# Three-layer interaction network over gathered embeddings followed by a top MLP

A Trainium2 kernel in raw Bass, and a series of changes to it. Each change is traced through the code, then its result is given.

The kernel processes 64 chunks of 512 columns, four chunks per 128-sample tile. Pool gathers embeddings, ACT and PE turn them into `x0stack`, and SP spreads its rows through `x0rows` into `x0rot` and `x0rep`. Each chunk walks an item list: DVE forms a product into one of eight `prod` slots, and PE contracts it into `ps_z0`, `ps_z1` or `ps_z2`; split items go through `hi` (ACT) and `lo` (DVE or Pool) first. ACT's ReLU copies produce `maps1`, `maps2` and `direct`, Pool sums `direct` into logits, and an MLP over all logits closes the kernel. Every engine runs in its own block, so counted semaphores such as `s_prod`, `s_hi` and `s_used` carry all cross-engine order.

## The inputs

The reference program's inputs, by name, type and shape:

~~~text
dense_ctx: float32 [2048, 16]
ids: int32 [2048, 39]
tbl_0: float32 [125000, 16]
tbl_1: float32 [125000, 16]
tbl_2: float32 [1250, 16]
tbl_3: float32 [125000, 16]
tbl_4: float32 [1000, 16]
tbl_5: float32 [1250, 16]
tbl_6: float32 [12500, 16]
tbl_7: float32 [1000, 16]
tbl_8: float32 [1000, 16]
tbl_9: float32 [125000, 16]
tbl_10: float32 [1250, 16]
tbl_11: float32 [1250, 16]
tbl_12: float32 [12500, 16]
tbl_13: float32 [1000, 16]
tbl_14: float32 [12500, 16]
tbl_15: float32 [1000, 16]
tbl_16: float32 [125000, 16]
tbl_17: float32 [125000, 16]
tbl_18: float32 [12500, 16]
tbl_19: float32 [12500, 16]
tbl_20: float32 [125000, 16]
tbl_21: float32 [1000, 16]
tbl_22: float32 [12500, 16]
tbl_23: float32 [12500, 16]
tbl_24: float32 [125000, 16]
tbl_25: float32 [12500, 16]
tbl_26: float32 [12500, 16]
tbl_27: float32 [12500, 16]
tbl_28: float32 [1250, 16]
tbl_29: float32 [12500, 16]
tbl_30: float32 [1000, 16]
tbl_31: float32 [1250, 16]
tbl_32: float32 [12500, 16]
tbl_33: float32 [1250, 16]
tbl_34: float32 [1000, 16]
tbl_35: float32 [12500, 16]
tbl_36: float32 [1000, 16]
tbl_37: float32 [1000, 16]
tbl_38: float32 [125000, 16]
W_top1: float32 [272, 512]
b_top1: float32 [512]
W_top2: float32 [512, 256]
b_top2: float32 [256]
W_top3: float32 [256, 1]
L0_rec_w0: float32 [39, 39, 128]
L0_rec_w1: float32 [39, 64, 128]
L0_rec_w2: float32 [39, 64, 128]
L0_rec_b0: float32 [128]
L0_rec_b1: float32 [128]
L0_rec_b2: float32 [128]
~~~

## The kernel

This version passes the check below.

~~~python
from contextlib import ExitStack
import concourse.bass as bass
from concourse import mybir
P = 128
B = 2048
F = 39
D = 16
S = 128
HALF = S // 2
BT = B // P
LANES = 4
Q = D // LANES
CHUNK = LANES * P
CHUNKS = BT * Q
ROT = 3
ROWS0 = ROT * F
ROTATIONS = list(range((F + 1) // 2))
T0 = -(-len(ROTATIONS) // ROT)
ROWS = F + ROT * T0
T1 = (F + 1) // 2
I0 = (T0 + 1) // 2
TILES0 = [tuple(range(2 * j, min(2 * j + 2, T0))) for j in range(I0)]
I1 = T1 // 2
PRODS = 8
HIS = 6
LOS = 4
SPREAD_PLACE = 3
TRANSPOSE_PLACE = 4
STACK_PLACE = 19
STORE_PAIR = 4
GATHER_PLACE = 2
SUM_PLACE = 8
LAG = 4
H1 = 512
H2 = 256
DENSE = 16
M1 = H1 // P
M2 = H2 // P
NB = 512
VOCAB = [125000, 125000, 1250, 125000, 1000, 1250, 12500, 1000, 1000, 125000, 1250, 1250, 12500, 1000, 12500,
         1000, 125000, 125000, 12500, 12500, 125000, 1000, 12500, 12500, 125000, 12500, 12500, 12500, 1250,
         12500, 1000, 1250, 12500, 1250, 1000, 12500, 1000, 1000, 125000]
ALU = mybir.AluOpType
ACT = mybir.ActivationFunctionType
F32 = mybir.dt.float32
I32 = mybir.dt.int32
F32R = mybir.dt.float32r
WHOLE, V, G = "whole", "V", "G"
KINDS1 = [WHOLE, V, WHOLE, G, G, V, G, WHOLE, G, V]
KINDS2 = [V, G, G, V, WHOLE, G, V, WHOLE, G, G]
HEAD2 = 7
LAYER1 = [(1, j, kind) for j, kind in enumerate(KINDS1)]
LAYER0 = [(0, j, WHOLE) for j in range(I0)]
LAYER2 = [(2, j, kind) for j, kind in enumerate(KINDS2)]
HEAD, TAIL = LAYER2[:HEAD2], LAYER2[HEAD2:]
MID = "T0TT000"
MIDDLE = [(TAIL if x == "T" else LAYER0)[MID[:i].count(x)] for i, x in enumerate(MID)]
ITEMS = LAYER1 + MIDDLE + HEAD
FIRST_ITEMS = LAYER1 + LAYER0 + HEAD
LAST_ITEMS = LAYER1 + TAIL + HEAD + TAIL
TWICE = len(TAIL)
def count(items, kinds):
    return sum(kind in kinds for _, _, kind in items)
NI = len(ITEMS)
NS = count(ITEMS, (V, G))
WHOLE1, WHOLE2 = ([j for _, j, kind in layer if kind == WHOLE] for layer in (LAYER1, LAYER2))
SPLIT1, SPLIT2 = ([j for _, j, kind in layer if kind != WHOLE] for layer in (LAYER1, LAYER2))
ALL = (WHOLE, V, G)
assert Q % 2 == 0 and NI % PRODS == 0 and NS * Q % HIS == 0 and NS * Q % LOS == 0 and len(TAIL) == 3
def wait_past(eng, sem, value):
    if not isinstance(value, int) or value > 0:
        eng.wait_ge(sem, value)
def before(c, kinds=ALL):
    start = count(LAYER0, kinds)
    if isinstance(c, int) and c == 0:
        return start
    return start + count(FIRST_ITEMS, kinds) + count(ITEMS, kinds) * (c - 1)
def items_of(c):
    if isinstance(c, int):
        return LAYER0 if c < 0 else FIRST_ITEMS if c == 0 else LAST_ITEMS if c == CHUNKS - 1 else ITEMS
    return ITEMS
def upto(c, k, kinds=ALL):
    own = count(items_of(c)[:k + 1], kinds)
    return own if isinstance(c, int) and c < 0 else before(c, kinds) + own
def at(c, layer, j, late=False):
    where = [k for k, item in enumerate(items_of(c)) if item[:2] == (layer, j)]
    return where[-1 if late else 0]
def place(items, k):
    return k - len(TAIL) if items is FIRST_ITEMS else k
def back(c, k, n, kinds=ALL):
    while True:
        for i in range(k - 1, -1, -1):
            n -= items_of(c)[i][2] in kinds
            if n == 0:
                return c, i
        if isinstance(c, int) and c < 0:
            return None
        c, k = c - 1, len(items_of(c - 1))
def dlrm_tower(nc, tables, ids, dense_t, ident, w0a, w0b, w1_whole, w2_whole, w_split, cin_bias, wt1, bt1,
               wt2, bt2, wt3, x0rows, logits, out):
    with ExitStack() as ctx:
        def sb(name, shape, dt=F32):
            return ctx.enter_context(nc.sbuf_tensor(name, shape, dt))
        def ps(name, shape, dt=F32):
            return ctx.enter_context(nc.psum_tensor(name, shape, dt))
        def sem(name):
            return ctx.enter_context(nc.semaphore(name))
        ident_sb = sb("ident_sb", [P, P])
        w0_sb = sb("w0_sb", [P, T0, S])
        w1_sb = sb("w1_sb", [P, 2 * len(WHOLE1), S])
        w2_sb = sb("w2_sb", [P, 2 * len(WHOLE2), S])
        w_hi = sb("w_hi", [P, NS, 2, S], F32R)
        w_lo = sb("w_lo", [P, NS, 2, S], F32R)
        cb_sb = sb("cb_sb", [P, 3])
        wt3_sb = sb("wt3_sb", [P, M2])
        bt1_sb = sb("bt1_sb", [P, M1])
        bt2_sb = sb("bt2_sb", [P, M2])
        ids_sb = sb("ids_sb", [P, F], I32)
        emb = sb("emb", [P, F, D])
        emb_rot = sb("emb_rot", [P, D, ROWS0])
        x0stack = sb("x0stack", [ROWS0, CHUNK])
        x0rot = sb("x0rot", [P, T0, CHUNK])
        x0rep = sb("x0rep", [P, TWICE + I1, 2, CHUNK])
        prod = sb("prod", [P, PRODS, 2, CHUNK])
        hi = sb("hi", [P, HIS, 2, CHUNK], F32R)
        lo = sb("lo", [P, LOS, 2, CHUNK], F32R)
        direct = sb("direct", [P, 2, 2, CHUNK])
        lanesum = sb("lanesum", [P, 2, CHUNK // 2])
        logit = sb("logit", [P, 2, P])
        ps_h = ps("ps_h", [P, 2, CHUNK])
        maps1 = ps("maps1", [P, CHUNK])
        maps2 = ps("maps2", [P, CHUNK])
        ps_z0 = ps("ps_z0", [P, CHUNK])
        ps_z1 = ps("ps_z1", [P, CHUNK])
        ps_z2 = ps("ps_z2", [P, CHUNK])
        ps_x = ps("ps_x", [P, CHUNK])
        stage0 = prod[:, 0:2, :, :].rearrange("p a b n -> p (a b n)")[:, 0:2 * T0 * S] \
            .rearrange("p (a g m) -> p a g m", a=2, m=S)
        stage = x0rep[:, 0:5, :, :].rearrange("p a b n -> p (a b n)")[:, 0:NS * 2 * S] \
            .rearrange("p (k g m) -> p k g m", g=2, m=S)
        once = x0rep[:, I1 - TWICE:I1, :, :].rearrange("p a b n -> p (a b n)")
        dense_sb = once[0:DENSE, 0:B]
        wt1_sb = once[:, B:B + 2 * H1].rearrange("p (k m) -> p k m", k=2)
        wt2_sb = x0rot[:, 0:2, :].rearrange("p a n -> p (a n)").rearrange("p (k m) -> p k m", k=M1)
        wt1d_sb = x0rot[0:DENSE, 2, 0:H1]
        all_logits = x0rep[:, 3:I1 - TWICE, :, :].rearrange("p a b n -> p (a b n)") \
            .rearrange("p (k n) -> p k n", k=2)
        hidden = x0rep[:, 0:3, :, :].rearrange("p a b n -> p (a b) n")
        y_sb = direct[0:1, :, :, :].rearrange("p a b n -> p (a b n)")
        ps_h1 = (ps_h[:, 0, :], ps_h[:, 1, :], maps1[:, :], maps2[:, :])
        s_ids = sem("s_ids")
        s_cin_w = sem("s_cin_w")
        s_mlp_c = sem("s_mlp_c")
        s_mlp_w = sem("s_mlp_w")
        s_spill = sem("s_spill")
        s_reload = sem("s_reload")
        s_store = sem("s_store")
        s_rot = sem("s_rot")
        s_rep = [sem(f"s_rep{j}") for j in range(I1)]
        s_gather = sem("s_gather")
        s_w0 = sem("s_w0")
        s_whi = sem("s_whi")
        s_wlo = sem("s_wlo")
        s_spread = sem("s_spread")
        s_xt = sem("s_xt")
        s_stack = sem("s_stack")
        s_prod = sem("s_prod")
        s_hi = sem("s_hi")
        s_lov = sem("s_lov")
        s_log = sem("s_log")
        s_used = sem("s_used")
        s_maps1 = sem("s_maps1")
        s_maps2 = sem("s_maps2")
        s_direct0 = sem("s_direct0")
        s_direct1 = sem("s_direct1")
        s_direct2 = sem("s_direct2")
        s_add = sem("s_add")
        s_sum = sem("s_sum")
        s_h1 = sem("s_h1")
        s_h1r = sem("s_h1r")
        s_h2 = sem("s_h2")
        s_h2r = sem("s_h2r")
        s_y = sem("s_y")
        s_yc = sem("s_yc")
        s_out = sem("s_out")
        CIN_LOADS = 7
        ADDS = 2 * Q
        block = ctx.enter_context(nc.Block())
        def pair(parity, j):
            return x0rep[:, j + (TWICE if parity and j >= HEAD2 else 0), :, :]
        def wait_lo(eng, c, k):
            kind = items_of(c)[k][2]
            eng.wait_ge(s_lov if kind == V else s_log, upto(c, k, (kind,)))
        def wait_split_free(eng, c, k, buffers):
            past = back(c, k, buffers, (V, G))
            if past:
                eng.wait_ge(s_used, upto(*past))
        def prod_slot(c, k):
            if isinstance(c, int) and c < 0:
                return k
            return (before(0 if isinstance(c, int) and c == 0 else 1) + k) % PRODS
        def split_slot(q, c, k, buffers):
            own = count(items_of(c)[:k], (V, G))
            return (before(c if isinstance(c, int) and c == 0 else Q + q, (V, G)) + own) % buffers
        def make_lo(eng, op, c, q, k, done):
            eng.wait_ge(s_hi, upto(c, k, (V, G)))
            wait_split_free(eng, c, k, LOS)
            op(lo[:, split_slot(q, c, k, LOS), :, :], prod[:, prod_slot(c, k), :, :],
               hi[:, split_slot(q, c, k, HIS), :, :].bitcast(F32),
               ALU.subtract).then_inc(done, 1)
        @block.sync
        def _(sp):
            def store_rows(n, parity):
                sp.wait_ge(s_stack, n + 1)
                sp.nop(nofuse=True)
                if not isinstance(n, int) or n > 1:
                    sp.wait_ge(s_prod, upto(n - 2, I1 - 1))
                    sp.nop(nofuse=True)
                for at_row, rows in ((0, F), (F, ROWS - F)):
                    sp.dma_start(x0rows[parity, at_row:at_row + rows, :], x0stack[0:rows, :]).then_inc(s_store, 16)
            def rotations(n, parity):
                sp.wait_ge(s_store, 32 * (n + 1))
                sp.nop(nofuse=True)
                if not isinstance(n, int) or n > 0:
                    c = n - 2
                    sp.wait_ge(s_prod, upto(c, at(c, 0, I0 - 1)))
                    sp.nop(nofuse=True)
                for i in range(ROT):
                    rows = x0rows[parity, i:i + 1, :]
                    tiles = bass.AP(rows.tensor, rows.offset, [[CHUNK, F], [ROT * CHUNK, T0], [1, CHUNK]])
                    sp.dma_start(x0rot[F * i:F * (i + 1), :, :], tiles).then_inc(s_rot, 16)
            def replicate(n, parity, then=False):
                c = n - 1
                for j in list(range(HEAD2, I1)) + list(range(HEAD2)):
                    if then and j == STORE_PAIR:
                        store_rows(n + 1, 1 - parity)
                    if (not isinstance(n, int) or n > 0) and (2, j) in [x[:2] for x in items_of(c)]:
                        sp.wait_ge(s_prod, upto(c, at(c, 2, j)))
                        sp.nop(nofuse=True)
                    for i in range(2):
                        rows = x0rows[parity, 4 * j + i:4 * j + i + 3:2, :]
                        sp.dma_start(pair(parity, j)[HALF * i:HALF * (i + 1), :, :],
                                     rows[None, :, :].broadcast_to([HALF, 2, CHUNK])).then_inc(s_rep[j], 16)
                if then:
                    rotations(n + 1, 1 - parity)
            def spill(t):
                sp.wait_ge(s_add, ADDS * (t + 1))
                sp.nop(nofuse=True)
                sp.dma_start(logits[:, :, bass.ds(P * t, P)], logit[:, :, :]).then_inc(s_spill, 16)
            def load_ids(t):
                sp.wait_ge(s_gather, 16 * F * t)
                sp.nop(nofuse=True)
                sp.dma_start(ids_sb[:, :], ids[bass.ds(t, 1), :, :].rearrange("o p f -> (o p) f")) \
                    .then_inc(s_ids, 16)
            def step(t, q):
                c = Q * t + q
                replicate(c + 1, (q + 1) % 2, items_of(c + 1) is not LAST_ITEMS)
            sp.dma_start(ids_sb[:, :], ids[0]).then_inc(s_ids, 16)
            for dst, src in ((stage, w_split.rearrange("p (k g) m -> p k g m", g=2)),
                             (stage0[:, 0, :, :], w0a), (stage0[:, 1, :, :], w0b),
                             (ident_sb[:, :], ident), (w1_sb[:, :, :], w1_whole),
                             (w2_sb[:, :, :], w2_whole), (cb_sb[:, :], cin_bias)):
                sp.dma_start(dst, src).then_inc(s_cin_w, 16)
            for dst, src in ((wt3_sb[:, :], wt3), (bt1_sb[:, :], bt1), (bt2_sb[:, :], bt2)):
                sp.dma_start(dst, src).then_inc(s_mlp_c, 16)
            load_ids(1)
            sp.wait_ge(s_wlo, 1)
            store_rows(0, 0)
            rotations(0, 0)
            replicate(0, 0, then=True)
            step(0, 0)
            step(0, 1)
            with sp.Fori(0, BT - 2) as t:
                load_ids(t + 2)
                for q in range(2, Q):
                    step(t, q)
                step(t + 1, 0)
                spill(t)
                step(t + 1, 1)
            for q in range(2, Q):
                step(BT - 2, q)
            step(BT - 1, 0)
            spill(BT - 2)
            for q in range(1, Q - 1):
                step(BT - 1, q)
            end = CHUNKS - 1
            sp.wait_ge(s_prod, upto(end, at(end, 2, I1 - 1)))
            sp.dma_start(dense_sb, dense_t).then_inc(s_mlp_w, 16)
            sp.dma_start(wt1_sb, wt1[0:2 * P, :].rearrange("(k p) m -> p k m", p=P)).then_inc(s_mlp_w, 16)
            sp.dma_start(wt1d_sb, wt1[2 * P:, :]).then_inc(s_mlp_w, 16)
            sp.dma_start(wt2_sb, wt2.rearrange("(k p) m -> p k m", p=P)).then_inc(s_mlp_w, 16)
            sp.wait_ge(s_spill, 16 * (BT - 1))
            sp.wait_ge(s_prod, upto(end, at(end, 2, HEAD2 - 1)))
            sp.dma_start(all_logits[:, :, 0:P * (BT - 1)], logits[:, :, 0:P * (BT - 1)]).then_inc(s_reload, 16)
            sp.wait_ge(s_yc, B // NB)
            sp.dma_start(out.rearrange("b o -> o b"), y_sb).then_inc(s_out, 16)
            sp.wait_ge(s_out, 16)
        @block.gpsimd
        def _(pool):
            def gather(t, fields):
                for f in fields:
                    pool.indirect_dma_start(
                        emb[:, f, :], None, tables[f][:, :],
                        bass.IndirectOffsetOnAxis(ap=ids_sb[:, f:f + 1], axis=0)).then_inc(s_gather, 16)
            def lane_sums(t, q):
                c, half = Q * t + q, CHUNK // 2
                r = direct[:, q % 2, :, :]
                pool.wait_ge(s_direct0, c + 1)
                pool.wait_ge(s_direct1, c + 1)
                pool.wait_ge(s_direct2, c + 1)
                done = ADDS * t + (2 * q - 1 if q else 0)
                wait_past(pool, s_add, done)
                if q == 0:
                    pool.tensor_tensor(lanesum[:, :, :], r[:, :, 0:half], r[:, :, half:], ALU.add) \
                        .then_inc(s_add, 1)
                    pool.wait_ge(s_add, done + 1)
                else:
                    pool.tensor_tensor(lanesum[:, :, :], lanesum[:, :, :], r[:, :, 0:half], ALU.add) \
                        .then_inc(s_add, 1)
                    pool.wait_ge(s_add, done + 1)
                    pool.tensor_tensor(lanesum[:, :, :], lanesum[:, :, :], r[:, :, half:], ALU.add) \
                        .then_inc(s_add, 1)
                    pool.wait_ge(s_add, done + 2)
                pool.sem_inc(s_sum, 1)
                if q == Q - 1:
                    last = isinstance(t, int) and t == BT - 1
                    if last:
                        pool.wait_ge(s_prod, upto(c, at(c, 2, HEAD2 - 1)))
                    else:
                        wait_past(pool, s_spill, 16 * t)
                    pool.tensor_tensor(all_logits[:, :, P * t:] if last else logit[:, :, :],
                                       lanesum[:, :, 0:P], lanesum[:, :, P:half], ALU.add).then_inc(s_add, 1)
            def step(t, q, tile=None, fields=()):
                c = Q * t + q
                items = items_of(c)
                mine = [k for k, (_, _, kind) in enumerate(items) if kind == G]
                start, summed = GATHER_PLACE if q == 2 else 0, SUM_PLACE
                fields = list(fields)
                for n, k in enumerate(mine):
                    if n == summed and (not isinstance(c, int) or c > 0):
                        lane_sums(*((t, q - 1) if q else (t - 1, Q - 1)))
                    if n == start and fields:
                        pool.wait_ge(s_ids, 16 * (tile + 1))
                        pool.nop(nofuse=True)
                        pool.wait_ge(s_spread, ROT * tile)
                        pool.nop(nofuse=True)
                    make_lo(pool, pool.tensor_tensor, c, q, k, s_log)
                    if n >= start and fields:
                        take = -(-len(fields) // (len(mine) - n))
                        gather(tile, fields[:take])
                        fields = fields[take:]
                assert not fields
            quarters = [range(F * i // 4, F * (i + 1) // 4) for i in range(4)]
            pool.wait_ge(s_ids, 16)
            gather(0, range(F))
            step(0, 0, 1, range(0, F // 2))
            step(0, 1, 1, range(F // 2, F))
            with pool.Fori(0, BT - 2) as t:
                step(t, 2, t + 2, quarters[0])
                step(t, 3, t + 2, quarters[1])
                step(t + 1, 0, t + 2, quarters[2])
                step(t + 1, 1, t + 2, quarters[3])
            step(BT - 2, 2)
            step(BT - 2, 3)
            for q in range(Q - 1):
                step(BT - 1, q)
            step(BT - 1, Q - 1)
            lane_sums(BT - 1, Q - 1)
        @block.vector
        def _(dve):
            def wait_prod_free(c, k):
                past = back(c, k, PRODS)
                if past is None:
                    return
                if items_of(past[0])[past[1]][2] == WHOLE:
                    dve.wait_ge(s_used, upto(*past))
                else:
                    wait_lo(dve, *past)
            def twice(x):
                return x[:, None, :].broadcast_to([P, 2, CHUNK])
            def rotate(n, j, slot):
                if j == 0:
                    dve.wait_ge(s_stack, n + 1)
                    dve.wait_ge(s_rot, 16 * ROT * (n + 1))
                tiles = len(TILES0[j])
                nc.vector.tensor_tensor(prod[0:ROWS0, slot, 0:tiles, :],
                                        x0stack[:, None, :].broadcast_to([ROWS0, tiles, CHUNK]),
                                        x0rot[0:ROWS0, 2 * j:2 * j + tiles, :], ALU.mult).then_inc(s_prod, 1)
            def product(c, q, k):
                layer, j, _ = items_of(c)[k]
                slot = prod_slot(c, k)
                wait_prod_free(c, k)
                if layer == 0:
                    rotate(c + 1, j, slot)
                    return
                chunk, parity, maps, made = c, q % 2, maps1, s_maps1
                if layer == 2:
                    maps, made = maps2, s_maps2
                    if j >= HEAD2 and k < at(c, 2, 0):
                        chunk, parity = c - 1, (q + 1) % 2
                if j == 0:
                    dve.wait_ge(made, 2 * (c + 1))
                dve.wait_ge(s_rep[j], 32 * (chunk + 1))
                nc.vector.tensor_tensor(prod[:, slot, :, :], pair(parity, j), twice(maps), ALU.mult) \
                    .then_inc(s_prod, 1)
            def step(t, q, late):
                c = Q * t + q
                items = items_of(c)
                for k, (layer, j, kind) in enumerate(items):
                    waits = items is LAST_ITEMS and (layer, j) == (2, 0)
                    while late and (late[0][3] <= k or waits):
                        ago, q1, k1, _ = late.pop(0)
                        make_lo(dve, nc.vector.tensor_tensor, c - ago, q1, k1, s_lov)
                    product(c, q, k)
                    if kind == V:
                        late.append((0, q, k, k + LAG))
                return [(ago + 1, q1, k1, due - len(items)) for ago, q1, k1, due in late]
            dve.wait_ge(s_cin_w, 16 * CIN_LOADS)
            nc.vector.tensor_tensor(w0_sb[:, :, :], stage0[:, 0, :, :], stage0[:, 1, :, :], ALU.add) \
                .then_inc(s_w0, 1)
            dve.wait_ge(s_whi, 1)
            nc.vector.tensor_tensor(w_lo[:, :, :, :], stage, w_hi[:, :, :, :].bitcast(F32),
                                    ALU.subtract).then_inc(s_wlo, 1)
            dve.wait_ge(s_w0, 1)
            for j in range(I0):
                rotate(0, j, j)
            late = []
            for q in range(Q):
                late = step(0, q, late)
            with dve.Fori(1, BT - 1) as t:
                for q in range(Q):
                    late = step(t, q, late)
            for q in range(Q):
                late = step(BT - 1, q, late)
            for _, q, k, _ in late:
                make_lo(dve, nc.vector.tensor_tensor, CHUNKS - 1, q, k, s_lov)
        @block.scalar
        def _(act):
            def spread(t):
                act.wait_ge(s_gather, 16 * F * (t + 1))
                wait_past(act, s_xt, Q * t)
                for i in range(ROT):
                    nc.scalar.activation(emb_rot[:, :, F * i:F * (i + 1)].rearrange("p d f -> p f d"),
                                         emb[:, :, :], ACT.Copy).then_inc(s_spread, 1)
            def stack_copy(n, made):
                act.wait_ge(s_xt, n + 1)
                wait_past(act, s_prod, made)
                wait_past(act, s_store, 32 * n)
                nc.scalar.activation(x0stack[:, :], ps_x[0:ROWS0, :], ACT.Copy).then_inc(s_stack, 1)
            def relu_maps(z, layer, rows, maps, contracted, done):
                act.wait_ge(s_used, contracted)
                for at in (0, HALF):
                    nc.scalar.activation(maps[at:at + HALF, :], z[rows:rows + HALF, :], ACT.Relu,
                                         bias=cb_sb[rows:rows + HALF, layer:layer + 1]).then_inc(done, 1)
            def relu_direct(z, layer, rows, parity, done):
                nc.scalar.activation(direct[rows:rows + HALF, parity, 0, :], z[rows:rows + HALF, :], ACT.Relu,
                                     bias=cb_sb[rows:rows + HALF, layer:layer + 1]).then_inc(done, 1)
            def relu2(c, parity, contracted):
                act.wait_ge(s_used, contracted)
                nc.scalar.activation(direct[:, parity, 1, :], ps_z2[:, :], ACT.Relu,
                                     bias=cb_sb[:, 2:3]).then_inc(s_direct2, 1)
            def round_hi(c, q, k):
                act.wait_ge(s_prod, upto(c, k))
                wait_split_free(act, c, k, HIS)
                nc.scalar.activation(hi[:, split_slot(q, c, k, HIS), :, :], prod[:, prod_slot(c, k), :, :],
                                     ACT.Copy).then_inc(s_hi, 1)
            def step(t, q):
                c = Q * t + q
                items = items_of(c)
                more, first = items is not LAST_ITEMS, items is FIRST_ITEMS
                ahead = more and items_of(c + 1) is not LAST_ITEMS
                head = at(c, 2, 0)
                for k, (layer, j, kind) in enumerate(items):
                    if k == head:
                        if not first:
                            act.wait_ge(s_prod, upto(c, at(c, 2, I1 - 1)))
                        relu_maps(ps_z1, 1, HALF, maps2, upto(c, I1 - 1), s_maps2)
                    if kind != WHOLE:
                        round_hi(c, q, k)
                    if k == SPREAD_PLACE and q == 2 and ahead:
                        spread(t + 1)
                    if k == place(items, STACK_PLACE) and ahead:
                        stack_copy(c + 2, upto(c, at(c, 0, I0 - 1)))
                    if k == head + 1:
                        relu_direct(ps_z1, 1, 0, q % 2, s_direct1)
                    if k == head + 3 and not first:
                        relu2(c - 1, (q + 1) % 2, upto(c, at(c, 2, I1 - 1)))
                    if k == head + 3 and more:
                        relu_maps(ps_z0, 0, 0, maps1, upto(c, at(c, 0, I0 - 1)), s_maps1)
                    if k == head + 6 and more:
                        wait_past(act, s_sum, c)
                        relu_direct(ps_z0, 0, HALF, (q + 1) % 2, s_direct0)
            act.wait_ge(s_cin_w, 16 * CIN_LOADS)
            nc.scalar.activation(w_hi[:, :, :, :], stage, ACT.Copy).then_inc(s_whi, 1)
            spread(0)
            stack_copy(0, 0)
            relu_maps(ps_z0, 0, 0, maps1, I0, s_maps1)
            relu_direct(ps_z0, 0, HALF, 0, s_direct0)
            stack_copy(1, I0)
            for q in range(Q):
                step(0, q)
            with act.Fori(1, BT - 1) as t:
                for q in range(Q):
                    step(t, q)
            for q in range(Q):
                step(BT - 1, q)
            end = CHUNKS - 1
            relu2(end, end % 2, upto(end, len(LAST_ITEMS) - 1))
            act.wait_ge(s_mlp_c, 16 * 3)
            def mlp(n):
                for m in range(M1):
                    act.wait_ge(s_h1, M1 * n + m + 1)
                    if m == 0:
                        wait_past(act, s_h2, M2 * n)
                    nc.scalar.activation(hidden[:, m, :], ps_h1[m], ACT.Relu,
                                         bias=bt1_sb[:, m:m + 1]).then_inc(s_h1r, 1)
                for m, z in enumerate((ps_z0, ps_z1)):
                    act.wait_ge(s_h2, M2 * n + m + 1)
                    if m == 0:
                        wait_past(act, s_y, n)
                    nc.scalar.activation(hidden[:, M1 + m, :], z[:, :], ACT.Relu,
                                         bias=bt2_sb[:, m:m + 1]).then_inc(s_h2r, 1)
                act.wait_ge(s_y, n + 1)
                nc.scalar.activation(y_sb[0:1, bass.ds(NB * n, NB)], ps_z2[0:1, :], ACT.Copy).then_inc(s_yc, 1)
            mlp(0)
            with act.Fori(1, B // NB) as n:
                mlp(n)
        @block.tensor
        def _(pe):
            def transposes(n, q):
                wait_past(pe, s_stack, n)
                for d in range(LANES):
                    last = nc.tensor.transpose(ps_x[0:ROWS0, P * d:P * (d + 1)],
                                               emb_rot[:, LANES * q + d, :], ident_sb[:, :])
                last.then_inc(s_xt, 1)
            def whole(item, slot, w, tiles, z, first, final, rows=P):
                pe.wait_ge(s_prod, item)
                for i, tile in enumerate(tiles):
                    last = nc.tensor.matmul(z[:, :], w[0:rows, tile, :], prod[0:rows, slot, i, :],
                                            start=first and i == 0, stop=final and i == len(tiles) - 1)
                last.then_inc(s_used, 1)
            def contract(c, q, k):
                layer, j, kind = items_of(c)[k]
                slot = prod_slot(c, k)
                z = (ps_z0, ps_z1, ps_z2)[layer]
                if j == 0:
                    wait_past(pe, (s_direct0, s_direct1, s_direct2)[layer], c + 1 if layer == 0 else c)
                if layer == 0:
                    whole(upto(c, k), slot, w0_sb, TILES0[j], z, j == 0, j == I0 - 1, ROWS0)
                    return
                if kind == WHOLE:
                    w, wholes = (w1_sb, WHOLE1) if layer == 1 else (w2_sb, WHOLE2)
                    tile = 2 * wholes.index(j)
                    whole(upto(c, k), slot, w, (tile, tile + 1), z, j == 0, j == I1 - 1)
                    return
                hi_slot, lo_slot = split_slot(q, c, k, HIS), split_slot(q, c, k, LOS)
                row = SPLIT1.index(j) if layer == 1 else len(SPLIT1) + SPLIT2.index(j)
                pe.wait_ge(s_hi, upto(c, k, (V, G)))
                for i in range(2):
                    for w in (w_lo, w_hi):
                        nc.tensor.matmul(z[:, :], w[:, row, i, :], hi[:, hi_slot, i, :],
                                         start=j == 0 and i == 0 and w is w_lo, stop=False)
                wait_lo(pe, c, k)
                for i in range(2):
                    last = nc.tensor.matmul(z[:, :], w_hi[:, row, i, :], lo[:, lo_slot, i, :],
                                            start=False, stop=j == I1 - 1 and i == 1)
                last.then_inc(s_used, 1)
            def step(t, q):
                c = Q * t + q
                items = items_of(c)
                ahead = items is not LAST_ITEMS and items_of(c + 1) is not LAST_ITEMS
                for k in range(len(items)):
                    if k == place(items, TRANSPOSE_PLACE) and ahead:
                        if q == Q - 2:
                            pe.wait_ge(s_spread, ROT * (t + 2))
                        transposes(c + 2, (q + 2) % Q)
                    contract(c, q, k)
            pe.wait_ge(s_cin_w, 16 * CIN_LOADS)
            pe.wait_ge(s_spread, ROT)
            for q in range(2):
                transposes(q, q)
            pe.wait_ge(s_w0, 1)
            for k in range(I0):
                contract(-1, 0, k)
            pe.wait_ge(s_wlo, 1)
            for q in range(Q):
                step(0, q)
            with pe.Fori(1, BT - 1) as t:
                for q in range(Q):
                    step(t, q)
            for q in range(Q):
                step(BT - 1, q)
            pe.wait_ge(s_mlp_c, 16 * 3)
            pe.wait_ge(s_mlp_w, 16 * 4)
            pe.wait_ge(s_reload, 16)
            pe.wait_ge(s_add, ADDS * BT)
            pe.wait_ge(s_direct2, CHUNKS)
            def mlp(n):
                cols = bass.ds(NB * n, NB)
                wait_past(pe, s_h1r, M1 * n)
                for m in range(M1):
                    ms = slice(P * m, P * (m + 1))
                    for k in range(2):
                        nc.tensor.matmul(ps_h1[m], wt1_sb[:, k, ms], all_logits[:, k, cols], start=k == 0, stop=False)
                    nc.tensor.matmul(ps_h1[m], wt1d_sb[:, ms], dense_sb[:, cols], start=False, stop=True) \
                        .then_inc(s_h1, 1)
                wait_past(pe, s_h2r, M2 * n)
                for m, z in enumerate((ps_z0, ps_z1)):
                    for k in range(M1):
                        pe.wait_ge(s_h1r, M1 * n + k + 1)
                        last = nc.tensor.matmul(z[:, :], wt2_sb[:, k, P * m:P * (m + 1)], hidden[:, k, :],
                                                start=k == 0, stop=k == M1 - 1)
                    last.then_inc(s_h2, 1)
                wait_past(pe, s_yc, n)
                for k in range(M2):
                    pe.wait_ge(s_h2r, M2 * n + k + 1)
                    last = nc.tensor.matmul(ps_z2[0:1, :], wt3_sb[:, k:k + 1], hidden[:, M1 + k, :],
                                            start=k == 0, stop=k == M2 - 1)
                last.then_inc(s_y, 1)
            mlp(0)
            with pe.Fori(1, B // NB) as n:
                mlp(n)
def kernel(**inputs):
    import numpy as np
    import concourse.bacc as bacc
    from concourse.bass_utils import run_bass_kernel_spmd as run
    f32 = np.float32
    x = {k: np.asarray(v) for k, v in inputs.items()}
    w0 = x["L0_rec_w0"]
    w0a, w0b = np.zeros((P, T0, S), f32), np.zeros((P, T0, S), f32)
    h = np.arange(F)
    for n, r in enumerate(ROTATIONS):
        t, i = divmod(n, ROT)
        k = (h + r) % F
        w0a[i * F + h, t] = w0[h, k]
        if r:
            w0b[i * F + h, t] = w0[k, h]
    def pairs(w):
        full = np.zeros((2 * T1, HALF, S), f32)
        full[:F] = w
        return np.ascontiguousarray(full.reshape(T1, P, S).transpose(1, 0, 2))
    swap = np.r_[HALF:S, 0:HALF]
    w1, w2 = pairs(x["L0_rec_w1"][:, :, swap]), pairs(x["L0_rec_w2"])
    def tiles(w, items):
        return np.ascontiguousarray(w[:, [2 * j + i for j in items for i in range(2)]])
    cin_bias = np.stack([x["L0_rec_b0"], x["L0_rec_b1"][swap], x["L0_rec_b2"]], axis=1)
    wt1 = x["W_top1"][np.r_[swap, S:S + S + DENSE]]
    arrays = {
        "ids": np.ascontiguousarray(x["ids"].reshape(BT, P, F)),
        "dense_t": np.ascontiguousarray(x["dense_ctx"].T),
        "ident": np.eye(P, dtype=f32),
        "w0a": w0a,
        "w0b": w0b,
        "w1_whole": tiles(w1, WHOLE1),
        "w2_whole": tiles(w2, WHOLE2),
        "w_split": np.concatenate([tiles(w1, SPLIT1), tiles(w2, SPLIT2)], axis=1),
        "cin_bias": np.ascontiguousarray(cin_bias),
        "wt1": np.ascontiguousarray(wt1),
        "bt1": np.ascontiguousarray(x["b_top1"].reshape(M1, P).T),
        "wt2": x["W_top2"],
        "bt2": np.ascontiguousarray(x["b_top2"].reshape(M2, P).T),
        "wt3": np.ascontiguousarray(x["W_top3"].reshape(M2, P).T),
    }
    tables = {f"tbl_{f}": x[f"tbl_{f}"] for f in range(F)}
    nc = bacc.Bacc("TRN2", target_bir_lowering=False, num_devices=1)
    def dram(name, a):
        return nc.dram_tensor(name, a.shape, mybir.dt.from_np(a.dtype), kind="ExternalInput").ap()
    tbl_aps = [dram(f"tbl_{f}", tables[f"tbl_{f}"]) for f in range(F)]
    aps = {name: dram(name, a) for name, a in arrays.items()}
    out = nc.dram_tensor("out", (B, 1), F32, kind="ExternalOutput").ap()
    x0rows = nc.dram_tensor("x0rows", (2, ROWS, CHUNK), F32, kind="Internal").ap()
    logits = nc.dram_tensor("logits", (P, 2, P * (BT - 1)), F32, kind="Internal").ap()
    dlrm_tower(nc, tbl_aps, x0rows=x0rows, logits=logits, out=out, **aps)
    arrays.update(tables)
    r = run(nc, [arrays], core_ids=[0])
    return r.results[0]["out"]
~~~

## The check

Each version is built for the chip and then run in the instruction-level simulator with its race detector on. The run must end, and the outputs must be finite and agree with the reference within bounds. A version can fail by a data race (a PSUM bank conflict among them), a semaphore race, a deadlock, NaN or inf, wrong values, a read of memory that it has not written, or a refusal by the build. The simulator fills memory that was never written with NaN and refuses most reads of bytes that still belong to an earlier tile.

## Change 1, to the kernel above

~~~diff
--- before.py
+++ after.py
@@ -30,7 +30,8 @@
 STORE_PAIR = 4
 GATHER_PLACE = 2
 SUM_PLACE = 8
-LAG = 4
+EARLY = 25
+LAG = 5
 H1 = 512
 H2 = 256
 DENSE = 16
@@ -46,14 +47,14 @@
 I32 = mybir.dt.int32
 F32R = mybir.dt.float32r
 WHOLE, V, G = "whole", "V", "G"
-KINDS1 = [WHOLE, V, WHOLE, G, G, V, G, WHOLE, G, V]
-KINDS2 = [V, G, G, V, WHOLE, G, V, WHOLE, G, G]
+KINDS1 = [WHOLE, G, WHOLE, V, V, G, WHOLE, G, V, G]
+KINDS2 = [G, V, G, WHOLE, V, WHOLE, G, V, G, G]
 HEAD2 = 7
 LAYER1 = [(1, j, kind) for j, kind in enumerate(KINDS1)]
 LAYER0 = [(0, j, WHOLE) for j in range(I0)]
 LAYER2 = [(2, j, kind) for j, kind in enumerate(KINDS2)]
 HEAD, TAIL = LAYER2[:HEAD2], LAYER2[HEAD2:]
-MID = "T0TT000"
+MID = "T0T0T00"
 MIDDLE = [(TAIL if x == "T" else LAYER0)[MID[:i].count(x)] for i, x in enumerate(MID)]
 ITEMS = LAYER1 + MIDDLE + HEAD
 FIRST_ITEMS = LAYER1 + LAYER0 + HEAD
@@ -155,6 +156,7 @@
         s_spill = sem("s_spill")
         s_reload = sem("s_reload")
         s_store = sem("s_store")
+        s_rot_start = sem("s_rot_start")
         s_rot = sem("s_rot")
         s_rep = [sem(f"s_rep{j}") for j in range(I1)]
         s_gather = sem("s_gather")
@@ -225,10 +227,12 @@
                     c = n - 2
                     sp.wait_ge(s_prod, upto(c, at(c, 0, I0 - 1)))
                     sp.nop(nofuse=True)
-                for i in range(ROT):
-                    rows = x0rows[parity, i:i + 1, :]
-                    tiles = bass.AP(rows.tensor, rows.offset, [[CHUNK, F], [ROT * CHUNK, T0], [1, CHUNK]])
-                    sp.dma_start(x0rot[F * i:F * (i + 1), :, :], tiles).then_inc(s_rot, 16)
+                start = isinstance(n, int) and n == 0
+                for first, tiles, landed in ((0, 2, s_rot_start), (2, T0 - 2, s_rot)) if start else ((0, T0, s_rot),):
+                    for i in range(ROT):
+                        rows = x0rows[parity, ROT * first + i:ROT * first + i + 1, :]
+                        rows = bass.AP(rows.tensor, rows.offset, [[CHUNK, F], [ROT * CHUNK, tiles], [1, CHUNK]])
+                        sp.dma_start(x0rot[F * i:F * (i + 1), first:first + tiles, :], rows).then_inc(landed, 16)
             def replicate(n, parity, then=False):
                 c = n - 1
                 for j in list(range(HEAD2, I1)) + list(range(HEAD2)):
@@ -353,8 +357,11 @@
             quarters = [range(F * i // 4, F * (i + 1) // 4) for i in range(4)]
             pool.wait_ge(s_ids, 16)
             gather(0, range(F))
-            step(0, 0, 1, range(0, F // 2))
-            step(0, 1, 1, range(F // 2, F))
+            pool.wait_ge(s_ids, 32)
+            pool.wait_ge(s_spread, ROT)
+            gather(1, range(EARLY))
+            step(0, 0, 1, range(EARLY, (EARLY + F) // 2))
+            step(0, 1, 1, range((EARLY + F) // 2, F))
             with pool.Fori(0, BT - 2) as t:
                 step(t, 2, t + 2, quarters[0])
                 step(t, 3, t + 2, quarters[1])
@@ -381,6 +388,10 @@
             def rotate(n, j, slot):
                 if j == 0:
                     dve.wait_ge(s_stack, n + 1)
+                start = isinstance(n, int) and n == 0
+                if start and j == 0:
+                    dve.wait_ge(s_rot_start, 16 * ROT)
+                if j == (1 if start else 0):
                     dve.wait_ge(s_rot, 16 * ROT * (n + 1))
                 tiles = len(TILES0[j])
                 nc.vector.tensor_tensor(prod[0:ROWS0, slot, 0:tiles, :],
@@ -612,14 +623,18 @@
                                                 start=k == 0, stop=k == M1 - 1)
                     last.then_inc(s_h2, 1)
                 wait_past(pe, s_yc, n)
+                if isinstance(n, int) and n == 0:
+                    pe.wait_ge(s_direct2, CHUNKS)
                 for k in range(M2):
                     pe.wait_ge(s_h2r, M2 * n + k + 1)
                     last = nc.tensor.matmul(ps_z2[0:1, :], wt3_sb[:, k:k + 1], hidden[:, M1 + k, :],
                                             start=k == 0, stop=k == M2 - 1)
                 last.then_inc(s_y, 1)
             mlp(0)
-            with pe.Fori(1, B // NB) as n:
+            with pe.Fori(1, B // NB - 1) as n:
                 mlp(n)
+            pe.wait_ge(s_add, ADDS * BT)
+            mlp(B // NB - 1)
 def kernel(**inputs):
     import numpy as np
     import concourse.bacc as bacc
~~~

The change reorders the split kinds and the middle items, raises the lag, gathers 25 of tile 1's fields early, splits the first rotation load over two semaphores and peels the last `mlp` call. Two things are to be checked: whether `s_rot_start` and `s_rot` together cover every `x0rot` tile that `rotate(0, j, slot)` reads, and whether the early gather overwrites `emb` and reads `ids_sb` only when both are ready.

`rotations(0, 0)` issues three copies into `x0rot` tiles 0 and 1, each adding 16 to `s_rot_start`, then three into tiles 2 to 6 on `s_rot`. `rotate(0, 0, 0)` reads tiles 0 and 1 after `dve.wait_ge(s_rot_start, 16 * ROT)`, 48 of 48. With j = 1 it waits for `s_rot` at 48 before tiles 2 and 3, and the later calls read 4 to 6 behind that wait. `rotations(1, 1)` first waits for `s_prod` at 4, so only the second group supplies those 48. Each later load adds 48, matching `16 * ROT * (n + 1)`.

`load_ids(1)` overwrites `ids_sb` only after `s_gather` reaches 16 * 39 = 624, and it raises `s_ids` to the 32 that Pool awaits. `pool.wait_ge(s_spread, ROT)` counts the three `spread(0)` copies out of `emb`. Fields 25, 7 and 7 make 39; `spread(1)` and `load_ids(2)` wait for 1248.

With `LAG = 5` the last layer-1 V item, k = 8, is due at 13, before `FIRST_ITEMS` waits on `s_maps2` at 14. `mlp` still runs for n = 0 to 3.

Verdict: it passes the check.

Result: the version passed the check.

## Change 2, to the kernel above

~~~diff
--- before.py
+++ after.py
@@ -22,11 +22,11 @@
 TILES0 = [tuple(range(2 * j, min(2 * j + 2, T0))) for j in range(I0)]
 I1 = T1 // 2
 PRODS = 8
-HIS = 6
+HIS = 4
 LOS = 4
-SPREAD_PLACE = 3
-TRANSPOSE_PLACE = 4
-STACK_PLACE = 19
+SPREAD_PLACE = 5
+TRANSPOSE_PLACE = 1
+STACK_PLACE = 20
 STORE_PAIR = 4
 GATHER_PLACE = 2
 SUM_PLACE = 8
@@ -46,14 +46,14 @@
 I32 = mybir.dt.int32
 F32R = mybir.dt.float32r
 WHOLE, V, G = "whole", "V", "G"
-KINDS1 = [WHOLE, V, WHOLE, G, G, V, G, WHOLE, G, V]
-KINDS2 = [V, G, G, V, WHOLE, G, V, WHOLE, G, G]
+KINDS1 = [WHOLE, G, V, WHOLE, G, WHOLE, G, V, G, V]
+KINDS2 = [G, WHOLE, G, V, V, WHOLE, G, G, V, G]
 HEAD2 = 7
 LAYER1 = [(1, j, kind) for j, kind in enumerate(KINDS1)]
 LAYER0 = [(0, j, WHOLE) for j in range(I0)]
 LAYER2 = [(2, j, kind) for j, kind in enumerate(KINDS2)]
 HEAD, TAIL = LAYER2[:HEAD2], LAYER2[HEAD2:]
-MID = "T0TT000"
+MID = "0T0TT00"
 MIDDLE = [(TAIL if x == "T" else LAYER0)[MID[:i].count(x)] for i, x in enumerate(MID)]
 ITEMS = LAYER1 + MIDDLE + HEAD
 FIRST_ITEMS = LAYER1 + LAYER0 + HEAD
@@ -483,9 +483,9 @@
                         stack_copy(c + 2, upto(c, at(c, 0, I0 - 1)))
                     if k == head + 1:
                         relu_direct(ps_z1, 1, 0, q % 2, s_direct1)
-                    if k == head + 3 and not first:
+                    if k == head + 4 and not first:
                         relu2(c - 1, (q + 1) % 2, upto(c, at(c, 2, I1 - 1)))
-                    if k == head + 3 and more:
+                    if k == head + 4 and more:
                         relu_maps(ps_z0, 0, 0, maps1, upto(c, at(c, 0, I0 - 1)), s_maps1)
                     if k == head + 6 and more:
                         wait_past(act, s_sum, c)
~~~

The change cuts `hi` to four slots, reorders the split kinds and middle items, and moves the spread, transpose, stack-copy, `relu2` and `maps1` places. Two things are to be checked: whether `place(items, TRANSPOSE_PLACE)` names an item in every list that must issue `transposes`, `FIRST_ITEMS` included, and whether ACT can reach `relu2` through four `hi` slots while PE waits on `s_direct2` at item `(2, 0)`.

`transposes` is issued when `k == place(items, TRANSPOSE_PLACE)`. `place` subtracts `len(TAIL)`, 3, for `FIRST_ITEMS`, so place 1 becomes -2, while k starts at 0. `ITEMS` has a place 1, and `LAST_ITEMS` needs none because `ahead` is false. Chunk 0 therefore never issues `transposes(2, 2)`, and `s_xt` stays at the 2 of the prologue.

In chunk 0 ACT reaches k = 20 - 3 = 17. It has rounded ten splits, seven in layer 1 and then k = 14, 16 and 17, and enters `stack_copy(2, ...)`, which waits for `s_xt` at 3. PE stands at k = 18, a V item that needs `s_hi` at 11. ACT rounds the eleventh split only behind `stack_copy`, and PE issues its next transpose, `transposes(3, 3)`, only in chunk 1. Each waits for the other, and `s_stack` stays at 2.

The four `hi` slots do not close this circle. `not first` skips `relu2` in chunk 0, and in `ITEMS` the fourth split before `head + 4` is `(2, 9)` at k = 14, ahead of `(2, 0)` at 17.

Verdict: it deadlocks.

Result: the version deadlocked.

~~~text
DeadlockException: Deadlock detected!
simulate(): machine quiescent with 37 timeline(s) still parked — deadlock:
  core 0 I-1035: parked on SemWait { wait: SyncWait { sync_type: semaphore, id: 126, ant_name: Some("s_hi"), wait_mode: sem_ge_imm, wait_value: Some(12), wait_reg: None }, receive_overhead_ns: 8 }
  core 0 I-130: parked on SemWait { wait: SyncWait { sync_type: semaphore, id: 124, ant_name: Some("s_stack"), wait_mode: sem_ge_imm, wait_value: Some(3), wait_reg: None }, receive_overhead_ns: 0 }
  core 0 I-1956: parked on SemWait { wait: SyncWait { sync_type: semaphore, id: 130, ant_name: Some("s_maps1"), wait_mode: sem_ge_imm, wait_value: Some(4), wait_reg: None }, receive_overhead_ns: 11 }
[cut]
~~~

## Change 3, to the kernel above

~~~diff
--- before.py
+++ after.py
@@ -24,8 +24,8 @@
 PRODS = 8
 HIS = 6
 LOS = 4
-SPREAD_PLACE = 3
-TRANSPOSE_PLACE = 4
+SPREAD_PLACE = 5
+TRANSPOSE_PLACE = 13
 STACK_PLACE = 19
 STORE_PAIR = 4
 GATHER_PLACE = 2
@@ -46,14 +46,14 @@
 I32 = mybir.dt.int32
 F32R = mybir.dt.float32r
 WHOLE, V, G = "whole", "V", "G"
-KINDS1 = [WHOLE, V, WHOLE, G, G, V, G, WHOLE, G, V]
-KINDS2 = [V, G, G, V, WHOLE, G, V, WHOLE, G, G]
+KINDS1 = [WHOLE, G, V, WHOLE, G, WHOLE, G, V, G, V]
+KINDS2 = [G, WHOLE, G, V, V, WHOLE, G, G, V, G]
 HEAD2 = 7
 LAYER1 = [(1, j, kind) for j, kind in enumerate(KINDS1)]
 LAYER0 = [(0, j, WHOLE) for j in range(I0)]
 LAYER2 = [(2, j, kind) for j, kind in enumerate(KINDS2)]
 HEAD, TAIL = LAYER2[:HEAD2], LAYER2[HEAD2:]
-MID = "T0TT000"
+MID = "0T0TT00"
 MIDDLE = [(TAIL if x == "T" else LAYER0)[MID[:i].count(x)] for i, x in enumerate(MID)]
 ITEMS = LAYER1 + MIDDLE + HEAD
 FIRST_ITEMS = LAYER1 + LAYER0 + HEAD
@@ -483,9 +483,9 @@
                         stack_copy(c + 2, upto(c, at(c, 0, I0 - 1)))
                     if k == head + 1:
                         relu_direct(ps_z1, 1, 0, q % 2, s_direct1)
-                    if k == head + 3 and not first:
+                    if k == head + 4 and not first:
                         relu2(c - 1, (q + 1) % 2, upto(c, at(c, 2, I1 - 1)))
-                    if k == head + 3 and more:
+                    if k == head + 4 and more:
                         relu_maps(ps_z0, 0, 0, maps1, upto(c, at(c, 0, I0 - 1)), s_maps1)
                     if k == head + 6 and more:
                         wait_past(act, s_sum, c)
~~~

The change reorders the split kinds and the middle items, and moves the spread, the transposes, `relu2` and the `maps1` copy to later items. Two things are to be checked: whether ACT reaches `relu2` at `head + 4` without needing an item that PE holds behind `s_direct2`, and whether `transposes` at place 13, shifted in `FIRST_ITEMS`, always runs before the `stack_copy` that waits on `s_xt`.

PE waits for `s_direct2` at c on item `(2, 0)`, k = 17 in `ITEMS`, and `relu2(c - 1, ...)` supplies that count. Before it ACT rounds `head`, `head + 2`, `head + 3` and `head + 4`. With six `hi` slots the last of these waits for the sixth split back: three in the head, then `(2, 9)`, `(2, 8)` and `(2, 7)`, which is k = 11. Its product, k = 21, reuses the slot of k = 13, and `relu2` itself waits for `(2, 9)` at 14. All lie before 17. `LAST_ITEMS` has its first tail at 10 to 12 and `head` at 13, so the same items come first there.

PE issues `transposes(c + 2, ...)` at k = 13, or 13 - 3 = 10 in `FIRST_ITEMS`. ACT's `stack_copy(c + 2, ...)` runs at 19, or 16, and waits for `s_xt` at c + 3: two prologue transposes plus one per chunk. The transposes need `s_stack` at c + 2, given in chunk c - 1 or the prologue, and for `q == 2` the `spread` at k = 5, which needs only earlier chunks' transposes and gathers. Every wait points backwards.

Verdict: it passes the check.

Result: the version passed the check.

## Change 4, on top of change 1

~~~diff
--- before.py
+++ after.py
@@ -343,7 +343,7 @@
                 for n, k in enumerate(mine):
                     if n == summed and (not isinstance(c, int) or c > 0):
                         lane_sums(*((t, q - 1) if q else (t - 1, Q - 1)))
-                    if n == start and fields:
+                    if n == start and fields and not (isinstance(c, int) and c < 2):
                         pool.wait_ge(s_ids, 16 * (tile + 1))
                         pool.nop(nofuse=True)
                         pool.wait_ge(s_spread, ROT * tile)
@@ -492,11 +492,11 @@
                         spread(t + 1)
                     if k == place(items, STACK_PLACE) and ahead:
                         stack_copy(c + 2, upto(c, at(c, 0, I0 - 1)))
-                    if k == head + 1:
+                    if k == head + 0:
                         relu_direct(ps_z1, 1, 0, q % 2, s_direct1)
-                    if k == head + 3 and not first:
+                    if k == head + 5 and not first:
                         relu2(c - 1, (q + 1) % 2, upto(c, at(c, 2, I1 - 1)))
-                    if k == head + 3 and more:
+                    if k == head + 5 and more:
                         relu_maps(ps_z0, 0, 0, maps1, upto(c, at(c, 0, I0 - 1)), s_maps1)
                     if k == head + 6 and more:
                         wait_past(act, s_sum, c)
@@ -532,6 +532,8 @@
                     nc.scalar.activation(hidden[:, M1 + m, :], z[:, :], ACT.Relu,
                                          bias=bt2_sb[:, m:m + 1]).then_inc(s_h2r, 1)
                 act.wait_ge(s_y, n + 1)
+                if isinstance(n, int) and n == 0:
+                    act.wait_ge(s_sum, CHUNKS)
                 nc.scalar.activation(y_sb[0:1, bass.ds(NB * n, NB)], ps_z2[0:1, :], ACT.Copy).then_inc(s_yc, 1)
             mlp(0)
             with act.Fori(1, B // NB) as n:
@@ -604,8 +606,8 @@
             pe.wait_ge(s_mlp_c, 16 * 3)
             pe.wait_ge(s_mlp_w, 16 * 4)
             pe.wait_ge(s_reload, 16)
-            pe.wait_ge(s_add, ADDS * BT)
-            pe.wait_ge(s_direct2, CHUNKS)
+            pe.wait_ge(s_direct0, CHUNKS)
+            pe.wait_ge(s_direct1, CHUNKS)
             def mlp(n):
                 cols = bass.ds(NB * n, NB)
                 wait_past(pe, s_h1r, M1 * n)
~~~

The change drops repeated gather waits for two chunks, moves three ReLU places, and starts the MLP on `s_direct0` and `s_direct1`, with an `s_sum` wait before `y_sb`. Two things are to be checked: whether the waits left before each `mlp` call cover every PSUM bank and `all_logits` column it touches, and whether `s_sum` at `CHUNKS` implies that every read of `direct` precedes the `y_sb` write.

`s_direct0` and `s_direct1` reach `CHUNKS`, 64, with the last `relu_direct` from `ps_z0` and `ps_z1`; the `relu_maps` reads precede them on ACT's FIFO queue. `maps1` and `maps2`, two banks of `ps_h1`, feed DVE products that PE has all contracted. `ps_z2` is written behind `pe.wait_ge(s_direct2, CHUNKS)`. Columns 0 to 1919 of `all_logits` come with `s_reload`; Pool's last add writes 1920 to 2047 and is the 128th on `s_add`. `mlp` for n = 0 to 2 reads below column 1536, and n = 3 follows `pe.wait_ge(s_add, ADDS * BT)`.

Each `lane_sums` waits for its own `s_add` counts before `pool.sem_inc(s_sum, 1)`, so 64 means all 64 have read `direct`; the add that follows reads `lanesum`. ACT issues `relu2(end, ...)`, which Pool needs, before this wait.

In chunks 0 and 1 the dropped waits repeat `s_ids` at 32 and `s_spread` at 3, passed before `gather(1, range(EARLY))`. Up to `head + 5` the oldest `hi` slot awaited by the head's last rounding is `(2, 7)`, ahead of `(2, 0)`.

Verdict: it passes the check.

Result: the version passed the check.

## Change 5, to the kernel above

~~~diff
--- before.py
+++ after.py
@@ -24,13 +24,13 @@
 PRODS = 8
 HIS = 6
 LOS = 4
-SPREAD_PLACE = 3
-TRANSPOSE_PLACE = 4
+SPREAD_PLACE = 5
+TRANSPOSE_PLACE = 13
 STACK_PLACE = 19
 STORE_PAIR = 4
 GATHER_PLACE = 2
 SUM_PLACE = 8
-LAG = 4
+LAG = 5
 H1 = 512
 H2 = 256
 DENSE = 16
@@ -53,7 +53,7 @@
 LAYER0 = [(0, j, WHOLE) for j in range(I0)]
 LAYER2 = [(2, j, kind) for j, kind in enumerate(KINDS2)]
 HEAD, TAIL = LAYER2[:HEAD2], LAYER2[HEAD2:]
-MID = "T0TT000"
+MID = "T0T0T00"
 MIDDLE = [(TAIL if x == "T" else LAYER0)[MID[:i].count(x)] for i, x in enumerate(MID)]
 ITEMS = LAYER1 + MIDDLE + HEAD
 FIRST_ITEMS = LAYER1 + LAYER0 + HEAD
@@ -481,11 +481,11 @@
                         spread(t + 1)
                     if k == place(items, STACK_PLACE) and ahead:
                         stack_copy(c + 2, upto(c, at(c, 0, I0 - 1)))
-                    if k == head + 1:
+                    if k == head + 0:
                         relu_direct(ps_z1, 1, 0, q % 2, s_direct1)
-                    if k == head + 3 and not first:
+                    if k == head + 5 and not first:
                         relu2(c - 1, (q + 1) % 2, upto(c, at(c, 2, I1 - 1)))
-                    if k == head + 3 and more:
+                    if k == head + 5 and more:
                         relu_maps(ps_z0, 0, 0, maps1, upto(c, at(c, 0, I0 - 1)), s_maps1)
                     if k == head + 6 and more:
                         wait_past(act, s_sum, c)
~~~

The change moves the spread and transposes later, raises the lag to 5, reorders the middle items and shifts three ReLU places around `head`. Two things are to be checked: whether DVE issues `make_lo` for item `(1, 9)` before it waits on `s_maps2` in `FIRST_ITEMS`, and whether ACT reaches `relu2` at `head + 5` without needing an item that PE holds behind `s_direct2`.

Item `(1, 9)` is a V item at k = 9, so `late` holds it with due place 9 + 5 = 14. In `FIRST_ITEMS` `head` is 10 + 4 = 14. The loop `while late and (late[0][3] <= k or waits):` runs before `product(c, q, k)`, so at k = 14 DVE issues that `make_lo` and only then `dve.wait_ge(made, 2 * (c + 1))`. ACT rounded k = 9 before its own `relu_maps` at 14, PE can finish layer 1, and `s_maps2` follows. In `LAST_ITEMS` `head` is 13, and `waits` flushes the list there.

PE holds `(2, 0)` of chunk c behind `s_direct2` at c. Up to `head + 5` ACT rounds `head`, `head + 1`, `head + 2`, `head + 3` and `head + 5`. The sixth split before `head + 5` is four in the head, then `(2, 9)` and `(2, 8)`; the last is k = 12 in `ITEMS` against `head` at 17. Its product, k = 22, reuses the slot of k = 14, whose `lo` Pool makes earlier. `relu2` waits for `(2, 9)` at 14. The transposes at 13 precede `stack_copy` at 19, so ACT passes that too.

Verdict: it passes the check.

Result: the version passed the check.

## Change 6, to the kernel above

~~~diff
--- before.py
+++ after.py
@@ -30,7 +30,8 @@
 STORE_PAIR = 4
 GATHER_PLACE = 2
 SUM_PLACE = 8
-LAG = 4
+EARLY = 25
+LAG = 5
 H1 = 512
 H2 = 256
 DENSE = 16
@@ -46,14 +47,14 @@
 I32 = mybir.dt.int32
 F32R = mybir.dt.float32r
 WHOLE, V, G = "whole", "V", "G"
-KINDS1 = [WHOLE, V, WHOLE, G, G, V, G, WHOLE, G, V]
-KINDS2 = [V, G, G, V, WHOLE, G, V, WHOLE, G, G]
+KINDS1 = [WHOLE, G, WHOLE, V, V, G, WHOLE, G, V, G]
+KINDS2 = [G, V, G, WHOLE, V, WHOLE, G, V, G, G]
 HEAD2 = 7
 LAYER1 = [(1, j, kind) for j, kind in enumerate(KINDS1)]
 LAYER0 = [(0, j, WHOLE) for j in range(I0)]
 LAYER2 = [(2, j, kind) for j, kind in enumerate(KINDS2)]
 HEAD, TAIL = LAYER2[:HEAD2], LAYER2[HEAD2:]
-MID = "T0TT000"
+MID = "T0T0T00"
 MIDDLE = [(TAIL if x == "T" else LAYER0)[MID[:i].count(x)] for i, x in enumerate(MID)]
 ITEMS = LAYER1 + MIDDLE + HEAD
 FIRST_ITEMS = LAYER1 + LAYER0 + HEAD
@@ -339,7 +340,7 @@
                 for n, k in enumerate(mine):
                     if n == summed and (not isinstance(c, int) or c > 0):
                         lane_sums(*((t, q - 1) if q else (t - 1, Q - 1)))
-                    if n == start and fields:
+                    if n == start and fields and not (isinstance(c, int) and c < 2):
                         pool.wait_ge(s_ids, 16 * (tile + 1))
                         pool.nop(nofuse=True)
                         pool.wait_ge(s_spread, ROT * tile)
@@ -353,8 +354,11 @@
             quarters = [range(F * i // 4, F * (i + 1) // 4) for i in range(4)]
             pool.wait_ge(s_ids, 16)
             gather(0, range(F))
-            step(0, 0, 1, range(0, F // 2))
-            step(0, 1, 1, range(F // 2, F))
+            pool.wait_ge(s_ids, 32)
+            pool.wait_ge(s_spread, ROT)
+            gather(1, range(EARLY))
+            step(0, 0, 1, range(EARLY, (EARLY + F) // 2))
+            step(0, 1, 1, range((EARLY + F) // 2, F))
             with pool.Fori(0, BT - 2) as t:
                 step(t, 2, t + 2, quarters[0])
                 step(t, 3, t + 2, quarters[1])
~~~

The change gathers 25 of tile 1's fields before chunk 0, skips the gather waits in the first two chunks, raises the lag to 5, and reorders split kinds and middle items. Two things are to be checked: whether the waits before `gather(1, range(EARLY))` protect `emb` and `ids_sb` for all of tile 1's gathers, and whether each lagged `make_lo` precedes every DVE wait that depends on it.

Pool issues all 39 gathers of tile 0 first. `load_ids(1)` waits for `s_gather` at 16 * 39 = 624 before it overwrites `ids_sb`, and `s_ids` at 32 is both loads landed. `pool.wait_ge(s_spread, ROT)` counts the three `spread(0)` copies that read `emb`. Pool then gathers 25 fields, and steps 0 and 1 gather 7 and 7, on the same queue behind those waits. `load_ids(2)` and `spread(1)` each wait for 1248, so `ids_sb` is not overwritten and `emb` not copied out again until all 78 gathers have landed. Inside `pool.Fori` c is no `int`, so the later waits remain.

The layer-1 V items are k = 3, 4 and 8, due at 8, 9 and 13. DVE waits on `s_maps2` at 14 in `FIRST_ITEMS`, 17 in `ITEMS` and 13 in `LAST_ITEMS`, and the `while` loop runs before `product`. A slot is reused eight items later, against a lag of five. `s_maps1` depends on contractions through `(0, 3)`, k = 16, and the tail's V item at k = 10 is due at 15. Only `head + 4` carries over, due at k = 2; ACT makes `maps1` at `head + 3` without it.

Verdict: it passes the check.

Result: the version passed the check.

## Change 7, on top of change 4

~~~diff
--- before.py
+++ after.py
@@ -24,8 +24,8 @@
 PRODS = 8
 HIS = 6
 LOS = 4
-SPREAD_PLACE = 3
-TRANSPOSE_PLACE = 4
+SPREAD_PLACE = 5
+TRANSPOSE_PLACE = 13
 STACK_PLACE = 19
 STORE_PAIR = 4
 GATHER_PLACE = 2
@@ -156,7 +156,6 @@
         s_spill = sem("s_spill")
         s_reload = sem("s_reload")
         s_store = sem("s_store")
-        s_rot_start = sem("s_rot_start")
         s_rot = sem("s_rot")
         s_rep = [sem(f"s_rep{j}") for j in range(I1)]
         s_gather = sem("s_gather")
@@ -227,12 +226,11 @@
                     c = n - 2
                     sp.wait_ge(s_prod, upto(c, at(c, 0, I0 - 1)))
                     sp.nop(nofuse=True)
-                start = isinstance(n, int) and n == 0
-                for first, tiles, landed in ((0, 2, s_rot_start), (2, T0 - 2, s_rot)) if start else ((0, T0, s_rot),):
+                for first, tiles in ((0, 2), (2, T0 - 2)) if isinstance(n, int) and n == 0 else ((0, T0),):
                     for i in range(ROT):
                         rows = x0rows[parity, ROT * first + i:ROT * first + i + 1, :]
                         rows = bass.AP(rows.tensor, rows.offset, [[CHUNK, F], [ROT * CHUNK, tiles], [1, CHUNK]])
-                        sp.dma_start(x0rot[F * i:F * (i + 1), first:first + tiles, :], rows).then_inc(landed, 16)
+                        sp.dma_start(x0rot[F * i:F * (i + 1), first:first + tiles, :], rows).then_inc(s_rot, 16)
             def replicate(n, parity, then=False):
                 c = n - 1
                 for j in list(range(HEAD2, I1)) + list(range(HEAD2)):
@@ -388,11 +386,11 @@
             def rotate(n, j, slot):
                 if j == 0:
                     dve.wait_ge(s_stack, n + 1)
-                start = isinstance(n, int) and n == 0
-                if start and j == 0:
-                    dve.wait_ge(s_rot_start, 16 * ROT)
-                if j == (1 if start else 0):
-                    dve.wait_ge(s_rot, 16 * ROT * (n + 1))
+                if not isinstance(n, int) or n > 0:
+                    if j == 0:
+                        dve.wait_ge(s_rot, 16 * ROT * (n + 2))
+                elif j < 2:
+                    dve.wait_ge(s_rot, 16 * ROT * (j + 1))
                 tiles = len(TILES0[j])
                 nc.vector.tensor_tensor(prod[0:ROWS0, slot, 0:tiles, :],
                                         x0stack[:, None, :].broadcast_to([ROWS0, tiles, CHUNK]),
~~~

The change moves the spread and transposes later and counts both parts of the first rotation load on `s_rot`, dropping `s_rot_start`. Two things are to be checked: whether `s_rot` at `16 * ROT` proves that the first three DMAs have landed in `x0rot` while the other three may be in flight, and whether `16 * ROT * (n + 2)` matches the increments issued for every later `n`.

`rotations(0, 0)` issues six copies on SP with no wait between them: three into `x0rot` tiles 0 and 1, then three into tiles 2 to 6, each with `.then_inc(s_rot, 16)`. DVE reads tiles 0 and 1 in `rotate(0, 0, 0)` after `dve.wait_ge(s_rot, 16 * ROT * (j + 1))`, 48 of a possible 96. The Trainium skill's page "DMA: Bandwidth & Descriptors" states that a copy's k engines finish independently, each adding 1, while SP adds 16 - k at once. The slowest dimension is 39, so k = 13 and SP adds 6 * 3 = 18. Five engines that finish all six copies add 30. The count is then 48 while eight engines have landed nothing, and DVE may read rows of tiles 0 and 1 that are not written. Increments of both groups mixed can meet this wait, on the chip as well.

The later counts agree. Load 0 adds 96 and each later load 48, so `16 * ROT * (n + 2)` is the total through n, and `rotations(1, 1)` waits for `s_prod` at 4. The wait at j = 1 takes all 96. Only the first wait is unsound.

Verdict: it fails with a semaphore race.

Result: the version failed with a semaphore race.

~~~text
SemaphoreRace: DVE (I-1878) waits for semaphore $107 s_rot >= 48, which can be met by SP (I-73) (incremented it to 16), SP (I-74) (incremented it to 32), SP (I-75) (incremented it to 48) and also by SP (I-76) (incremented it to 64), SP (I-77) (incremented it to 80), SP (I-78) (incremented it to 96): on hardware the wait may pass after either.
~~~
